# A change to a kernel

A Trainium2 kernel in raw Bass. Each change is traced through the code before it is run; then its result is given, and at the end why.

## The inputs

From the reference program:

~~~python
kernel_name = 'mk_flamingo_gated_d1_seqx_r8_7cd998'
~~~

The reference program's inputs, by name, type and shape:

~~~text
x: float32 [32, 56, 128]
ctx_1024: float32 [32, 1500, 128]
g_xattn: float32 [1]
g_ffn: float32 [1]
L0_xattn_qkv_w: float32 [384, 128]
L0_xattn_qkv_b: float32 [384]
L0_xattn_sa_out_w: float32 [128, 128]
L0_xattn_sa_out_b: float32 [128]
L0_xattn_in_proj_w: float32 [384, 128]
L0_xattn_in_proj_b: float32 [384]
L0_xattn_mha_out_w: float32 [128, 128]
L0_xattn_mha_out_b: float32 [128]
L0_xattn_lin1_w: float32 [512, 128]
L0_xattn_lin1_b: float32 [512]
L0_xattn_lin2_w: float32 [128, 512]
L0_xattn_lin2_b: float32 [128]
L0_xattn_ln1_g: float32 [128]
L0_xattn_ln1_b: float32 [128]
L0_xattn_ln2_g: float32 [128]
L0_xattn_ln2_b: float32 [128]
L0_xattn_ln3_g: float32 [128]
L0_xattn_ln3_b: float32 [128]
L0_ffn_router_w: float32 [4, 128, 4]
L0_ffn_router_b: float32 [4, 4]
L0_ffn_ln_g: float32 [4, 4, 128]
L0_ffn_ln_b: float32 [4, 4, 128]
L0_ffn_w1: float32 [4, 4, 128, 512]
L0_ffn_b1: float32 [4, 4, 512]
L0_ffn_w2: float32 [4, 4, 512, 128]
L0_ffn_b2: float32 [4, 4, 128]
~~~

## The kernel

This version passes the check below. Parts that the changes do not touch are left out, as marked.

~~~python
import concourse.bass as bass
from concourse import mybir
from contextlib import ExitStack
B, NQ, NKEY, C = 32, 56, 1500, 128
HEADS, HD = 8, 16
FF = 512
LAYERS, EXPERTS = 4, 4
TOK = B * NQ
P = 128
TP = PAIR = 2 * NQ
TILES = TOK // TP
KT, KP = 12, 125
QW = HEADS * NQ
STRIPS, SR = 4, 32
GROUPS, GT = 3, 4
KW = NKEY // GROUPS
CB = 8
CW = CB * NQ
CHUNKS = TOK // CW
CT = CW // TP
FT = FF // P
MS = 64.0
SQUARES = 9
COLUMNS = 10 + FT + LAYERS * EXPERTS
ROWS = 3 * P + LAYERS * EXPERTS + 2
EPS = 1e-5
WS = 64.0
def flamingo_block(nc, x, ctx_t, squares, columns, rows, dense, moe_columns, w1, w2, b2, out):
    f32, f16 = mybir.dt.float32, mybir.dt.float16
    ALU, ACT, AX = mybir.AluOpType, mybir.ActivationFunctionType, mybir.AxisListType
    add, sub, mul = ALU.add, ALU.subtract, ALU.mult
    es = ExitStack()
    with es:
        def sb(name, shape, dt=f32):
            return es.enter_context(nc.sbuf_tensor(name, shape, dt))
        def sem(name):
            return es.enter_context(nc.semaphore(name))
# ... lines 38 to 74 left out
        def early(words, dt=f32):
            v = q_region[:, at[0]:at[0] + words]
            at[0] += words
            return v if dt is f32 else v.bitcast(dt)
        k32 = [early(NKEY + 4) for i in range(2)]
        k16 = [early((NKEY + 4) // 2, f16) for i in range(2)]
        v_own = [early(KT * 2 * P).rearrange("p (t h w) -> p t h w", t=KT, h=HEADS) for i in range(2)]
        probs = [early(GT * QW).rearrange("p (s n) -> p s n", s=STRIPS) for i in range(2)]
        t32 = [sb(f"t32_{i}", [P, NKEY]) for i in range(2)]
        t_hi = [sb(f"t_hi{i}", [P, NKEY], f16) for i in range(2)]
        t_gate = sb("t_gate", [P, 1])
        t_lo = [sb(f"t_lo{i}", [P, NKEY], f16) for i in range(2)]
        qo = sb("qo", [P, B, PAIR])
        q16 = [sb(f"q16_{i}", [P, PAIR], f16) for i in range(2)]
        q32 = [sb(f"q32_{i}", [P, PAIR]) for i in range(2)]
        part_max = sb("part_max", [P, STRIPS, GROUPS])
        neg_max = sb("neg_max", [P, STRIPS])
        neg16 = sb("neg16", [P, STRIPS], f16)
        ident16 = sb("ident16", [P, P], f16)
        shift16 = [sb(f"shift16_{i}", [P, PAIR], f16) for i in range(2)]
        o_raw = sb("o_raw", [P, PAIR])
        sums = sb("sums", [P, PAIR])
        inverse = sb("inverse", [P, PAIR])
        w1_raw = sb("w1_raw", [P, EXPERTS, FF])
        w2_raw = sb("w2_raw", [P, EXPERTS * FT, P])
        def region(chunk, words, dt=f32, at=0):
            v = q_region[:, chunk * CB * QW + at:chunk * CB * QW + at + words]
            return v if dt is f32 else v.bitcast(dt)
        EW, HW = EXPERTS * FF // 2, FT * CW
# ... lines 104 to 128 left out
        psum = es.enter_context(nc.psum_tensor("psum", [P, 8, 512], f32))
        bank = [psum[:, i, :] for i in range(8)]
# ... lines 131 to 141 left out
        k_mm, k_done, k16_done, v_mm, v_done = (sem(n) for n in ("k_mm", "k_done", "k16_done", "v_mm", "v_done"))
        max_mm, max_read, neg_found, neg_ready, shift_mm, shift_ready = (
            sem(n) for n in ("max_mm", "max_read", "neg_found", "neg_ready", "shift_mm", "shift_ready"))
# ... lines 145 to 160 left out
        LN_IN, LN_ONE, LN_TWO, LN_THREE, LN_OUTER = range(5)
        LN_SLOT = (0, 1, 0, 1, 2)
        BR = 32
        def chunk(c):
            return slice(CT * c, CT * (c + 1)) if is_int(c) else bass.ds(c * CT, CT)
        def tiles_of(bank_i):
            return bank[bank_i][0:TP, :].rearrange("p (t c) -> p t c", t=CT)
        def units_before(l, g, e):
            return g * EXPERTS + (CHUNKS * EXPERTS * l + e)
# ... lines 170 to 177 left out
        def chained(engine, s, base):
            done = [0]
            def link(ins):
                done[0] += 1
                ins.then_inc(s, 1)
                engine.wait_ge(s, base + done[0])
            return link
        def router_terms(m):
            slot = m % 4
            return e_stds[0:TP, slot, :], lg_biases[0:TP, slot, :, :]
        def routed(m):
            return lg_two[:, m % 2], best_two[:, m % 2], second_two[:, m % 2]
        def follower(l, g):
            if is_int(g, 0):
                return CHUNKS * l + CHUNKS - 1, l, CHUNKS - 1
            if l == LAYERS - 1:
                return None
            return g + (CHUNKS * (l + 1) - 1), l + 1, g - 1
        def late(l, g):
            if l == 0 and g < 2:
                return None
            if is_int(g, 0):
                return follower(l - 1, CHUNKS - 1)
            return follower(l, g - 1)
        def settled(l, g):
            m = CHUNKS * l + g + 1
            return None if m == CHUNKS * LAYERS else (m, m % CHUNKS)
        block = es.enter_context(nc.Block())
        def seq_pairs(engine, step):
            step(0, 0)
            step(1, 1)
# ... lines 209 to 212 left out
            step(B - 1, 1)
        def asked(b):
            c, part = divmod(b - (CB + 1), CB)
            return (c, part) if 0 <= c < CHUNKS - 1 else (None, None)
        ASK_BANK, LAST_BANK = 4, 7
        def dense_bank(c, q):
            return q % 2 if c else (5, 6, 7, 0)[q]
        def dense_back(c):
            return 4 + c % 2
        def is_int(b, v=None):
            return type(b) is int and (v is None or b == v)
        def one(v, b):
            return v[:, b, :] if is_int(b) else v[:, bass.ds(b, 1), :].rearrange("p o w -> p (o w)")
        K_BANKS, V_BANKS, SHIFT_BANK = (7, 7, 6), (7, 7, 7), 5
        M_BANKS = (5, 6) * 6
        MAXES = STRIPS * GROUPS
        PAIRS = MAXES // 2
        @block.sync
        def _(sp):
            x_v = x.rearrange("(t p) c -> p t c", p=TP)
            for c in range(CHUNKS):
                sp.dma_start(x_tm[0:TP, chunk(c), :], x_v[:, chunk(c), :]).then_inc(x_loaded[c], 16)
            for b in range(2):
                sp.dma_start(t32[b][:], ctx_t[b]).then_inc(t_loaded[b], 16)
            sp.dma_start(dense_s[:], dense).then_inc(w_loaded, 16)
            sp.dma_start(moe_columns_s[:], moe_columns).then_inc(moe_loaded, 16)
            sp.dma_start(w1_raw[:], w1[0]).then_inc(w1_loaded, 16)
            sp.dma_start(w2_raw[:], w2[0]).then_inc(w2_loaded, 16)
            for l in range(LAYERS):
                sp.wait_ge(b2_cleared, l + 1)
                for row in (0, BR):
                    sp.dma_start(b2_raw[l][row:row + 1, :], b2[l:l + 1, :]).then_inc(b2_loaded, 16)
            def load_t(b, par):
                sp.wait_ge(t_split, b - 1)
                sp.dma_start(t32[par][:], ctx_t[b] if is_int(b) else ctx_t[bass.ds(b, 1), :, :].rearrange("o p n -> (o p) n")).then_inc(t_loaded[par], 16)
            with sp.Fori(1, B // 2) as i:
                for par in range(2):
                    load_t(i * 2 + par, par)
            for l in range(1, LAYERS):
                sp.wait_ge(w_split, 2 * EXPERTS * l - EXPERTS)
                sp.dma_start(w1_raw[:], w1[l]).then_inc(w1_loaded, 16)
                sp.wait_ge(w_split, 2 * EXPERTS * l)
                sp.dma_start(w2_raw[:], w2[l]).then_inc(w2_loaded, 16)
            out_v = out.rearrange("(t p) c -> p t c", p=TP)
            for g in range(CHUNKS):
                sp.wait_ge(out_ready, g + 1)
                sp.dma_start(out_v[:, chunk(g), :], x_tm[0:TP, chunk(g), :]).then_inc(out_stored, 16)
            sp.wait_ge(out_stored, 16 * CHUNKS)
        @block.gpsimd
        def _(pool):
            steps = [0]
            def step(ins):
                steps[0] += 1
                ins.then_inc(pool_step, 1)
                pool.wait_ge(pool_step, steps[0])
# ... lines 268 to 270 left out
            nc.gpsimd.memset(ones32[:], 1.0).then_inc(consts_made, 1)
            nc.gpsimd.memset(scale_h[:], MS / SR).then_inc(consts_made, 1)
            nc.gpsimd.memset(ones_w[:], 1.0).then_inc(consts_made, 1)
            nc.gpsimd.tensor_copy(ident16[:, :], ident[:, :]).then_inc(consts_made, 1)
            for i in range(2):
                nc.gpsimd.memset(v_own[i][0:KP, :, :, HD:SR], 1.0).then_inc(consts_made, 1)
            for l in range(LAYERS):
                nc.gpsimd.memset(b2_raw[l][:, :], 0.0).then_inc(b2_cleared, 1)
# ... lines 279 to 283 left out
            T = nc.gpsimd.tensor_tensor
            def scale(k, c):
                at = LN_SLOT[k], slice(CT * c, CT * (c + 1))
                pool.wait_ge(var_ready[k], c + 1)
                step(T(ln_scale[0:TP, *at], ln_var[0:TP, *at], neghalf[0:TP, :], ALU.pow))
                T(ln_shift[0:TP, *at], ln_neg[0:TP, *at], ln_scale[0:TP, *at], mul).then_inc(scale_ready[k], 1)
            def t_high(b, par):
                pool.wait_ge(t_loaded[par], 16 * (b // 2 + 1) if is_int(b) else (b - par) * 8 + 16)
                if not (is_int(b) and b < 2):
                    pool.wait_ge(v_mm, (b - 1) * GROUPS)
                T(t_gate[:, :], ones32[:, 0:1], ones32[:, 0:1], mul)
                nc.gpsimd.tensor_scalar(t_hi[par][:, :], t32[par][:, :], ones32[:, 0:1], 1.0, mul, mul).then_inc(t_cast, 1)
            def t_low(b, par):
                pool.wait_ge(t_cast, b + 1)
                T(t_lo[par][:, :], t32[par][:, :], t_hi[par][:, :], sub).then_inc(t_split, 1)
            def key_half(b, par, r):
                pool.wait_ge(k_done, b * GROUPS + (r + 1))
                keys = slice(r * KW, (r + 1) * KW)
                T(k16[par][:, keys], k32[par][:, keys], ones32[:, 0:1].to_broadcast([P, KW]), mul).then_inc(k16_done, 1)
            def query_half(b, par):
                pool.wait_ge(q_done, b // CB + 1 if is_int(b) else CHUNKS)
                nc.gpsimd.tensor_copy(q16[par][:, :], one(qo, b)[:, 0:PAIR]).then_inc(q16_done, 1)
            def query_copy(b, par):
                nc.gpsimd.tensor_copy(q32[par][:, :], one(qo, b)[:, 0:PAIR]).then_inc(q32_done, 1)
            scale(LN_IN, 0)
            scale(LN_IN, 1)
# ... lines 310 to 328 left out
            def residual_bias(c):
                if c == 0:
                    pool.wait_ge(rows_gated, 1)
                    pool.wait_ge(normed[LN_IN], CHUNKS)
                T(x_tm[0:TP, chunk(c), :], x_tm[0:TP, chunk(c), :], b3_row[0:TP, None, :].to_broadcast([TP, CT, P]), add).then_inc(x_biased, 1)
            def divide(b):
                pool.wait_ge(inv_ready, b + 1)
                T(qo[:, b, 0:PAIR], o_raw[:, 0:PAIR], inverse[:, :], mul).then_inc(ctx_done, 1)
            def split_piece(l, k):
                s, e = l % 2, k % EXPERTS
# ... lines 339 to 357 left out
            def sequence(b, par):
                if b < B - 2:
                    t_high(b + 2, par)
                    t_low(b + 2, par)
                    c, part = asked(b)
                    if part == 1:
                        scale(LN_TWO, c)
                    key_half(b + 2, par, 0)
                    query_half(b + 2, par)
                    key_half(b + 2, par, 1)
                    if b:
                        divide(b - 1)
                    key_half(b + 2, par, 2)
                    query_copy(b + 2, par)
                    if b < 2:
                        residual_bias(b)
                else:
                    if b == B - 2:
                        split_ready(0)
                    at = EXPERTS * (b - (B - 2))
                    for k in range(at, at + EXPERTS - 1):
                        split_piece(0, k)
                    divide(b - 1)
                    split_piece(0, at + EXPERTS - 1)
                    residual_bias(b - (B - 2) + 2)
# ... lines 383 to 385 left out
            TS = nc.gpsimd.tensor_scalar
            E_LINKS = 6
# ... lines 388 to 411 left out
            GATE_LINKS = 5
# ... lines 413 to 422 left out
            def weigh_experts(m, g):
# ... lines 424 to 428 left out
                link(T(best[a], best[a], picked[a], add))
                TS(comb_s[a, g, :, :], best[a], 0.5 / WS, None, mul).then_inc(comb_ready, 1)
            pool.wait_ge(w_loaded, 16)
            def first_routing(m):
                normalise_e(m, 0, lambda i: y_tm[0:TP, CT * m + i, :])
# ... lines 434 to 449 left out
            first_routing(3)
            def pieces(l, k0, k1):
                for k in range(k0, k1):
                    split_piece(l + 1, k)
# ... lines 454 to 478 left out
        def _(act):
            for dst, src in fold_loads:
                act.dma_start(dst, src).then_inc(fold_loaded, 16)
            def normalise(k, c, src, dst):
                act.wait_ge(scale_ready[k], c + 1)
                for i in range(CT):
                    t = CT * c + i
                    last = nc.scalar.activation(dst[0:TP, t, :], src(t, i), ACT.Identity, bias=ln_shift[0:TP, LN_SLOT[k], t:t + 1],
                                                scale=ln_scale[0:TP, LN_SLOT[k], t:t + 1])
                last.then_inc(normed[k], 1)
            def gained(c, bank_i, gain, s):
                a = {} if gain is None else {"scale": gain[:, 0:1], "bias": gain[:, 1:2]}
                nc.scalar.activation(f_t[:, c * CW:(c + 1) * CW], bank[bank_i][:, 0:CW], ACT.Identity, **a).then_inc(s, 1)
            def key_copy(b, par, r0=0, r1=GROUPS):
                for r in range(r0, r1):
                    act.wait_ge(k_mm, b * GROUPS + (r + 1))
                    nc.scalar.activation(k32[par][:, r * KW:(r + 1) * KW], bank[K_BANKS[r]][:, 0:KW], ACT.Copy, scale=1.0 / WS).then_inc(k_done, 1)
            def value_copy(b, par, g0=0, g1=GROUPS):
                for g in range(g0, g1):
                    act.wait_ge(v_mm, b * GROUPS + (g + 1))
                    nc.scalar.activation(v_own[par][0:KP, GT * g:GT * (g + 1), :, 0:HD],
                                         bank[V_BANKS[g]][0:KP, :].rearrange("p (t h w) -> p t h w", t=GT, h=HEADS), ACT.Copy, scale=1.0 / WS).then_inc(v_done, 1)
            def input_norm(c):
                normalise(LN_IN, c, lambda t, i: x_tm[0:TP, t, :], y_tm)
            def turned(c):
                act.wait_ge(y_tr, c + 1)
                gained(c, 0, None, y_tr_evac)
            def query_columns(c):
                act.wait_ge(q_mm, c + 1)
                for half in range(2):
                    last = nc.scalar.activation(qo[:, c * CB:(c + 1) * CB, half * NQ:(half + 1) * NQ],
                                                bank[3 + half][:, 0:CW].rearrange("p (b n) -> p b n", b=CB),
                                                ACT.Identity, bias=bq_s[half], scale=HD ** -0.5)
                last.then_inc(q_done, 1)
            def first_norm(c):
                normalise(LN_ONE, c, lambda t, i: z_tm[0:TP, t, :], z_tm)
# ... lines 515 to 517 left out
            turned(1)
            act.wait_ge(fold_loaded, 16 * len(fold_loads))
            nc.scalar.activation(gates, gates, ACT.Tanh).then_inc(gates_done, 1)
            key_copy(0, 0, 0, 1)
# ... lines 522 to 543 left out
            def probabilities(b, g, ring):
                act.wait_ge(score_mm, b * GROUPS + (g + 1))
                if not (is_int(b, 0) and g < 2):
                    act.wait_ge(pv_mm, b * GROUPS + (g - 1))
                nc.scalar.activation(probs[ring][0:KP, :, :], psum[0:KP, 0:STRIPS, 0:QW], ACT.Exp).then_inc(prob_done, 1)
            def copy_sums(b):
                act.wait_ge(pv_mm, b * GROUPS + GROUPS)
                if not is_int(b, 0):
                    act.wait_ge(ctx_done, b)
                nc.scalar.copy(o_raw[:, :], bank[4][:, 0:PAIR]).then_inc(o_copied, 1)
            def tokens_copy(c, bank_i):
                act.wait_ge(ca_back, c + 1)
                nc.scalar.copy(z_tm[0:TP, chunk(c), :], tiles_of(bank_i)).then_inc(ca_copied, 1)
            def second_norm(c):
                normalise(LN_TWO, c, lambda t, i: z_tm[0:TP, t, :], z_tm)
            def second_gained(c, bank_i):
                act.wait_ge(x2_tr, c + 1)
                gained(c, bank_i, ln2_s, x2_tr_evac)
            def dense_hidden(c, q):
                k = c * FT + q
                act.wait_ge(ff1_mm, k + 1)
                nc.scalar.activation(ffh[c][:, q, :], bank[dense_bank(c, q)][:, 0:CW], ACT.Relu, bias=l1b_s[:, q:q + 1]).then_inc(ff1_act, 1)
            def sequence(b, par):
                c, part = asked(b)
                probabilities(b, 0, par)
                if b:
                    copy_sums(b - 1)
                if part == 1:
                    tokens_copy(c, ASK_BANK)
                if part == 3:
                    second_gained(c, ASK_BANK)
                if b < B - 1:
                    value_copy(b + 1, 1 - par, 0, 1)
                probabilities(b, 1, 1 - par)
                if b == B - 1:
                    dense_hidden(0, 0)
                else:
                    value_copy(b + 1, 1 - par, 1, 2)
                    if part == 2:
                        second_norm(c)
                    value_copy(b + 1, 1 - par, 2, 3)
                if b < B - 2:
                    key_copy(b + 2, par, 0, 1)
                probabilities(b, 2, par)
                if b < B - 2:
                    key_copy(b + 2, par, 1, GROUPS)
            for b in range(B):
                sequence(b, b % 2)
            dense_hidden(0, 1)
            dense_hidden(0, 2)
            copy_sums(B - 1)
            nc.scalar.activation(gap[0:TP], gap[0:TP], ACT.Gelu)
            def split_xt(m, g):
                act.wait_ge(xt_mm, m + 1)
                nc.scalar.copy(xt_hi[:, bass.ds(g * CW, CW)], bank[6][:, 0:CW]).then_inc(xthi_done, 1)
            def gate(m):
                act.wait_ge(gap_ready, m + 1)
                nc.scalar.activation(gap[0:TP], gap[0:TP], ACT.Tanh, scale=0.5).then_inc(gate_tanh, 1)
            def bank_tiles(i_bank):
                return lambda t, i: bank[i_bank][0:TP, i * P:(i + 1) * P]
            def third_norm(c):
                normalise(LN_THREE, c, bank_tiles(dense_back(c)), z_tm)
            def outer_norm(c):
                normalise(LN_OUTER, c, lambda t, i: x_tm[0:TP, t, :], y_tm)
# ... lines 608 to 633 left out
                def half(q):
                    act.wait_ge(gelu_done, u * FT + (q + 1))
                    nc.scalar.copy(h_hi[par][:, q, :], h32[par][:, q, :]).then_inc(hhi_done, 1)
# ... lines 637 to 684 left out
        def _(dve):
            steps = [0]
            def step(ins):
                steps[0] += 1
                ins.then_inc(vec_step, 1)
                dve.wait_ge(vec_step, steps[0])
            V = nc.vector
            def variances(k, c, src):
                for i in range(CT):
                    last = V.bn_stats(stats[0:TP, i, :], src(CT * c + i, i))
                step(last)
                for i in range(CT):
                    last = V.bn_aggr(mv[0:TP, i, :], stats[0:TP, i, :])
                step(last)
                at = LN_SLOT[k], slice(CT * c, CT * (c + 1))
                V.tensor_scalar(ln_neg[0:TP, *at], mv[0:TP, :, 0], -1.0, None, mul)
                V.tensor_scalar(ln_var[0:TP, *at], mv[0:TP, :, 1], EPS, None, add).then_inc(var_ready[k], 1)
            def input_statistics(c):
                dve.wait_ge(x_loaded[c], 16)
                variances(LN_IN, c, lambda t, i: x_tm[0:TP, t, :])
            input_statistics(0)
            input_statistics(1)
            input_statistics(2)
            dve.wait_ge(fold_loaded, 16 * len(fold_loads))
            kv = squares_s[:, 5:7, :]
            step(V.tensor_scalar(kv, kv, WS, None, mul))
            step(V.tensor_copy(kv_hi[:], kv))
            V.tensor_tensor(kv_lo[:], kv, kv_hi[:], sub).then_inc(kv_split, 1)
            dve.wait_ge(folds_mm, 1)
# ... lines 714 to 717 left out
            V.tensor_copy(rw_sum[:].rearrange("p l e -> p (l e)"), bank[3][:, 260:276])
            step(V.tensor_scalar(rw_s, rw_s, WS, None, mul))
            step(V.tensor_copy(rw_hi[:], rw_s))
            V.tensor_tensor(rw_lo[:], rw_s, rw_hi[:], sub).then_inc(folds_done, 1)
            dve.wait_ge(folds_done, 2)
            input_statistics(3)
            def maximum(b, j):
                dve.wait_ge(max_mm, b * MAXES + (2 * j + 2))
                r, st = divmod(2 * j, STRIPS)
                V.tensor_reduce(out=part_max[0:PAIR, st:st + 2, r], in_=psum[0:PAIR, 5:7, 0:KW], axis=AX.X, op=ALU.max).then_inc(max_read, 1)
            def shift(b, par):
                dve.wait_ge(max_read, b * PAIRS + PAIRS)
                V.tensor_reduce(out=neg_max[0:PAIR, :], in_=part_max[0:PAIR, :, :], axis=AX.X, op=ALU.max, negate=True).then_inc(neg_found, 1)
                dve.wait_ge(neg_found, b + 1)
                V.tensor_scalar(neg16[0:PAIR, :], neg_max[0:PAIR, :], 1.0 / MS, None, mul).then_inc(neg_ready, 1)
                dve.wait_ge(shift_mm, b + 1)
                V.tensor_copy(shift16[par][:, :], bank[SHIFT_BANK][:, 0:PAIR]).then_inc(shift_ready, 1)
            def copy_b1(l, bank_i):
                dve.wait_ge(b1_mm, l + 1)
                V.tensor_copy(b1_rows[:, :], bank[bank_i][:, :]).then_inc(b1_copied, 1)
            def fold_b1(l, bank_i, at=256):
                dve.wait_ge(b1_turned, l + 1)
                turned = bank[bank_i][:, at:at + EXPERTS * FT].rearrange("p (q e) -> p e q", q=FT)
                V.tensor_tensor(b1_fold[l % 2][:].rearrange("p (e q) -> p e q", e=EXPERTS), turned,
                                b1_s[:, l, :].rearrange("p (e q) -> p e q", e=EXPERTS), add).then_inc(b1_done, 1)
            def attended(c):
                z = z_tm[0:TP, chunk(c), :]
                dve.wait_ge(normed[LN_IN], c + 1)
                if c < 2:
                    step(V.tensor_tensor(z, y_tm[0:TP, chunk(c), :], sa_bias[0:TP, None, :].to_broadcast([TP, CT, P]), add))
                dve.wait_ge(sa_mm, c + 1)
                V.tensor_tensor(z, tiles_of(1), z if c < 2 else y_tm[0:TP, chunk(c), :], add).then_inc(sa_added, 1)
            def first_statistics(c):
                dve.wait_ge(sa_added, c + 1)
                variances(LN_ONE, c, lambda t, i: z_tm[0:TP, t, :])
            def first_gained(c):
                dve.wait_ge(z_tr, c + 1)
                V.tensor_scalar(f_t[:, c * CW:(c + 1) * CW], bank[2][:, 0:CW], ln1_s[:, 0:1], ln1_s[:, 1:2], mul, add).then_inc(z_tr_evac, 1)
# ... lines 756 to 781 left out
            own_sums = [HD + i % HD for i in range(SR)]
            def gather_sums(b):
                dve.wait_ge(o_copied, b + 1)
                V.stream_shuffle(sums[:, :], o_raw[:, :], own_sums).then_inc(sums_ready, 1)
            def invert_sums(b):
                dve.wait_ge(sums_ready, b + 1)
                if b:
                    dve.wait_ge(ctx_done, b)
                V.reciprocal(inverse[:, :], sums[:, :]).then_inc(inv_ready, 1)
            def to_residual(c, bank_i, bias, s):
                V.scalar_tensor_tensor(out=f_t[:, c * CW:(c + 1) * CW], in0=bank[bank_i][:, 0:CW], scalar=bias[:, 0:1],
                                       in1=f_t[:, c * CW:(c + 1) * CW], op0=add, op1=add).then_inc(s, 1)
            def asked_residual(c, bank_i):
                dve.wait_ge(ca_mm, c + 1)
                to_residual(c, bank_i, ca_bias, ca_added)
            def tile_statistics(c):
                dve.wait_ge(ca_copied, c + 1)
                for i in range(CT):
                    last = V.bn_stats(stats[0:TP, i, :], z_tm[0:TP, CT * c + i, :])
                step(last)
            def token_variances(k, c):
                for i in range(CT):
                    last = V.bn_aggr(mv[0:TP, i, :], stats[0:TP, i, :])
                step(last)
                at = LN_SLOT[k], slice(CT * c, CT * (c + 1))
                V.tensor_scalar(ln_neg[0:TP, *at], mv[0:TP, :, 0], -1.0, None, mul)
                V.tensor_scalar(ln_var[0:TP, *at], mv[0:TP, :, 1], EPS, None, add).then_inc(var_ready[k], 1)
            def sequence(b, par):
                more = b < B - 1
                c, part = asked(b)
                for j in range(PAIRS):
                    if more:
                        maximum(b + 1, j)
                    if j == 1:
                        if part == 0:
                            asked_residual(c, ASK_BANK)
                        if part == 1:
                            tile_statistics(c)
                    if b and j == 2:
                        gather_sums(b - 1)
                    if part == 1 and j == 3:
                        token_variances(LN_TWO, c)
                    if b and j == 4:
                        invert_sums(b - 1)
                if more:
                    shift(b + 1, 1 - par)
            def output_bias(l):
                if l == 0:
                    dve.wait_ge(b2_loaded, 16 * 2 * LAYERS)
                rows = slice(0, P)
                step(V.tensor_scalar(b2_raw[l][rows, :], b2_raw[l][rows, :], WS, None, mul))
                step(V.tensor_copy(b2_parts[l][rows, :], b2_raw[l][rows, :]))
                V.tensor_tensor(b2_parts[l][BR:BR + 1, :], b2_raw[l][BR:BR + 1, :], b2_parts[l][BR:BR + 1, :], sub).then_inc(b2_ready, 1)
# ... lines 835 to 840 left out
            def bank_tiles(i_bank):
                return lambda t, i: bank[i_bank][0:TP, i * P:(i + 1) * P]
            def outer_residual(c):
                dve.wait_ge(normed[LN_THREE], c + 1)
                z, xc = z_tm[0:TP, chunk(c), :], x_tm[0:TP, chunk(c), :]
                step(V.tensor_tensor(z, z, g3_row[0:TP, None, :].to_broadcast([TP, CT, P]), mul))
                dve.wait_ge(x_biased, c + 1)
                step(V.tensor_tensor(xc, xc, z, add))
                variances(LN_OUTER, c, lambda t, i: x_tm[0:TP, t, :])
            def e_statistics(m, src):
                if not is_int(m, 0):
                    dve.wait_ge(e_normed, m)
                for i in range(CT):
                    last = V.bn_stats(e_stats_s[0:TP, i, :], src(i))
                last.then_inc(e_stats, 1)
            def split_xt(m, g):
                dve.wait_ge(xthi_done, m + 1)
                V.tensor_tensor(xt_lo[:, bass.ds(g * CW, CW)], bank[6][:, 0:CW], xt_hi[:, bass.ds(g * CW, CW)], sub).then_inc(xtlo_done, 1)
            RANK_LINKS = 5
# ... lines 860 to 883 left out
            def dense_residual(c):
                dve.wait_ge(ff2_mm, c + 1)
                to_residual(c, 2 + c % 2, l2b_s, ff2_added)
            def third_variances(c):
                dve.wait_ge(ff_back, c + 1)
                variances(LN_THREE, c, bank_tiles(dense_back(c)))
            def routing_statistics(c):
                dve.wait_ge(normed[LN_OUTER], c + 1)
                e_statistics(c, lambda i: y_tm[0:TP, CT * c + i, :])
# ... lines 893 to 909 left out
            def low_parts(l, g, e):
                u, par = units_before(l, g, e), e % 2
                for q in range(FT):
                    dve.wait_ge(hhi_done, u * FT + (q + 1))
                    V.tensor_tensor(h_lo[par][:, q, :], h32[par][:, q, :], h_hi[par][:, q, :], sub).then_inc(hlo_done, 1)
# ... lines 915 to 933 left out
            def finish(g):
                V.scalar_tensor_tensor(out=x_tm[0:TP, chunk(g), :], in0=y_grp[0:TP],
                                       scalar=gates[0:TP, 1:2], in1=x_tm[0:TP, chunk(g), :], op0=mul, op1=add).then_inc(out_ready, 1)
# ... lines 937 to 1002 left out
        def _(pe):
            def mm(dst, lhs, rhs, start=True, stop=True):
                return nc.tensor.matmul(dst, lhs, rhs, start=start, stop=stop)
            pe.wait_ge(fold_loaded, 16 * len(fold_loads))
            pe.wait_ge(consts_made, 6)
            mm(bank[3][:, 0:128], sa_wv_s, sa_wot_s)
# ... lines 1009 to 1012 left out
            def to_features(c, src, bank_i, s):
                for i in range(CT):
                    last = nc.tensor.transpose(bank[bank_i][:, i * TP:(i + 1) * TP], src[0:TP, CT * c + i, :], ident[0:TP, 0:TP])
                last.then_inc(s, 1)
            def to_tokens(c, bank_i, s):
                for i in range(CT):
                    t = CT * c + i
                    last = nc.tensor.transpose(bank[bank_i][0:TP, i * P:(i + 1) * P], f_t[:, t * TP:(t + 1) * TP], ident[:])
                last.then_inc(s, 1)
            def queries(c):
                if c == 0:
                    pe.wait_ge(folds_done, 2)
                else:
                    pe.wait_ge(q_done, c)
                for half in range(2):
                    last = mm(bank[3 + half][:, 0:CW], wq_s[half], f_t[:, c * CW:(c + 1) * CW])
                last.then_inc(q_mm, 1)
            def key_rows(b, par, r):
                if r == 0:
                    pe.wait_ge(t_split, b + 1)
                dst, keys = bank[K_BANKS[r]][:, 0:KW], slice(r * KW, (r + 1) * KW)
                mm(dst, kv_hi[:, 0, :], t_hi[par][:, keys], True, False)
                mm(dst, kv_hi[:, 0, :], t_lo[par][:, keys], False, False)
                mm(dst, kv_lo[:, 0, :], t_hi[par][:, keys], False, True).then_inc(k_mm, 1)
            def value_tiles(b, par, g, i0=0, i1=GT):
                for i in range(i0, i1):
                    t = GT * g + i
                    dst, keys = bank[V_BANKS[g]][0:KP, i * P:(i + 1) * P], slice(t * KP, (t + 1) * KP)
                    mm(dst, t_hi[par][:, keys], kv_hi[:, 1, :], True, False)
                    mm(dst, t_hi[par][:, keys], kv_lo[:, 1, :], False, False)
                    last = mm(dst, t_lo[par][:, keys], kv_hi[:, 1, :], False, True)
                if i1 == GT:
                    last.then_inc(v_mm, 1)
            def maximum(b, par, k):
                r, st = divmod(k, STRIPS)
                rows = slice(st * SR, (st + 1) * SR)
                if k == 0:
                    pe.wait_ge(q16_done, b + 1)
                if st == 0:
                    pe.wait_ge(k16_done, b * GROUPS + (r + 1))
                mm(bank[M_BANKS[k]][0:PAIR, 0:KW], q16[par][rows, :], k16[par][rows, r * KW:(r + 1) * KW]).then_inc(max_mm, 1)
            def spread_shift(b):
                pe.wait_ge(neg_ready, b + 1)
                for st in range(STRIPS):
                    last = mm(bank[SHIFT_BANK][st * SR:(st + 1) * SR, 0:PAIR], neg16[0:PAIR, st:st + 1].to_broadcast([PAIR, SR]),
                              ident16[0:PAIR, 0:PAIR])
                last.then_inc(shift_mm, 1)
            def scores(b, par, g):
                if g == 0:
                    pe.wait_ge(q32_done, b + 1)
                    pe.wait_ge(shift_ready, b + 1)
                if not (is_int(b, 0) and g == 0):
                    pe.wait_ge(prob_done, b * GROUPS + g)
                for st in range(STRIPS):
                    rows = slice(st * SR, (st + 1) * SR)
                    nc.tensor.matmul(bank[st][0:KP, 0:QW].rearrange("p (t n) -> p t n", t=GT), scale_h[rows, 0:KP],
                                     shift16[par][rows, None, :].to_broadcast([SR, GT, PAIR]), start=True, stop=False)
                for i in range(GT):
                    t = GT * g + i
                    for st in range(STRIPS):
                        rows = slice(st * SR, (st + 1) * SR)
                        last = mm(bank[st][0:KP, i * PAIR:(i + 1) * PAIR], k32[par][rows, t * KP:(t + 1) * KP],
                                  q32[par][rows, :], False, i == GT - 1)
                last.then_inc(score_mm, 1)
            def weighted(b, par, g, ring, i0=0, i1=GT):
                if i0 == 0:
                    pe.wait_ge(prob_done, b * GROUPS + (g + 1))
                    if g == 0:
                        pe.wait_ge(v_done, b * GROUPS + GROUPS)
                        if not is_int(b, 0):
                            pe.wait_ge(o_copied, b)
                for i in range(i0, i1):
                    t = GT * g + i
                    for half in range(2):
                        for st in range(STRIPS):
                            last = nc.tensor.matmul(bank[4][st * SR:(st + 1) * SR, half * NQ:(half + 1) * NQ], v_own[par][0:KP, t, 2 * st + half, :],
                                                    probs[ring][0:KP, st, i * PAIR + half * NQ:i * PAIR + (half + 1) * NQ],
                                                    start=t == 0 and half == 0, stop=t == KT - 1, skip_group_check=True)
                if i1 == GT:
                    last.then_inc(pv_mm, 1)
# ... lines 1093 to 1100 left out
            def fold_b1_columns(l, bank_i, at=256):
                pe.wait_ge(b1_copied, l + 1)
                for q in range(FT):
                    dst = bank[bank_i][:, at + q * EXPERTS:at + (q + 1) * EXPERTS]
                    last = mm(dst, b1_rows[:, q * P:(q + 1) * P], ident[:, :].rearrange("p (e r) -> p e r", e=EXPERTS)[:, :, 0:1])
                last.then_inc(b1_turned, 1)
            def turn_input(c):
                pe.wait_ge(normed[LN_IN], c + 1)
                if c:
                    pe.wait_ge(y_tr_evac, c)
                to_features(c, y_tm, 0, y_tr)
# ... lines 1112 to 1124 left out
            def turn_first(c):
                pe.wait_ge(normed[LN_ONE], c + 1)
                if c:
                    pe.wait_ge(z_tr_evac, c)
                to_features(c, z_tm, 2, z_tr)
            def ask(c):
                pe.wait_ge(z_tr_evac, c + 1)
                queries(c)
            def first_maxima(k):
                if k:
                    pe.wait_ge(max_read, k // 2)
                else:
                    pe.wait_ge(k_done, GROUPS)
                maximum(0, 0, k)
                maximum(0, 0, k + 1)
            def first_values(g):
                pe.wait_ge(k_done, 2) if g == 0 else pe.wait_ge(v_done, g)
                value_tiles(0, 0, g)
            turn_input(0)
            turn_input(1)
            attend_self(0)
            pe.wait_ge(kv_split, 1)
            key_rows(0, 0, 0)
            attend_self(1)
            pe.wait_ge(k_done, 1)
            key_rows(0, 0, 1)
            key_rows(0, 0, 2)
# ... lines 1152 to 1167 left out
            turn_first(2)
            pe.wait_ge(v_done, GROUPS)
            key_rows(1, 1, 0)
            first_maxima(6)
            ask(2)
            first_maxima(8)
            turn_first(3)
            pe.wait_ge(k_done, GROUPS + 1)
            key_rows(1, 1, 1)
            fold_b1_columns(0, 0)
# ... lines 1178 to 1183 left out
            def project(c, bank_i):
                pe.wait_ge(ctx_done, (c + 1) * CB)
                for k in range(2):
                    last = mm(bank[bank_i][:, 0:CW], wo_s[k], qo[:, c * CB:(c + 1) * CB, k * NQ:(k + 1) * NQ], k == 0, k == 1)
                last.then_inc(ca_mm, 1)
            def asked_tokens(c, bank_i):
                pe.wait_ge(ca_added, c + 1)
                to_tokens(c, bank_i, ca_back)
            def asked_features(c, bank_i):
                pe.wait_ge(normed[LN_TWO], c + 1)
                to_features(c, z_tm, bank_i, x2_tr)
            def dense_rows(c, q):
                k = c * FT + q
                if q == 0:
                    if c == 0:
                        pe.wait_ge(w_loaded, 16)
                    pe.wait_ge(x2_tr_evac, c + 1)
                if k == 4:
                    pe.wait_ge(ff1_act, 4)
                if k >= 6:
                    pe.wait_ge(ff1_act, k - 1)
                mm(bank[dense_bank(c, q)][:, 0:CW], l1_s[:, q * P:(q + 1) * P], f_t[:, c * CW:(c + 1) * CW]).then_inc(ff1_mm, 1)
# ... lines 1206 to 1212 left out
            def dense_tokens(c):
                pe.wait_ge(ff2_added, c + 1)
                if c == 0:
                    pe.wait_ge(o_copied, B)
                if c >= 2:
                    pe.wait_ge(normed[LN_THREE], c - 1)
                to_tokens(c, dense_back(c), ff_back)
            def sequence(b, par):
                more, keys = not is_int(b, B - 1), not (is_int(b) and b >= B - 2)
                def maxima(k):
                    if k == 0:
                        pe.wait_ge(k_done, b * GROUPS + 2 * GROUPS)
                    else:
                        pe.wait_ge(max_read, (b + 1) * PAIRS + k // 2)
                    maximum(b + 1, 1 - par, k)
                    maximum(b + 1, 1 - par, k + 1)
                scores(b, par, 0)
                if more:
                    maxima(0)
                if not is_int(b, 0):
                    weighted(b - 1, 1 - par, 2, 1 - par)
                if more:
                    value_tiles(b + 1, 1 - par, 0, 0, 2)
                    maxima(2)
                    c, part = asked(b)
                    if part == 0:
                        pe.wait_ge(o_copied, b)
                        project(c, ASK_BANK)
                    if part == 1:
                        pe.wait_ge(o_copied, b)
                        asked_tokens(c, ASK_BANK)
                    if part == 3:
                        pe.wait_ge(o_copied, b)
                        asked_features(c, ASK_BANK)
                    value_tiles(b + 1, 1 - par, 0, 2, 4)
                else:
                    dense_rows(0, 0)
                scores(b, par, 1)
                if more:
                    maxima(4)
                    pe.wait_ge(v_done, b * GROUPS + (GROUPS + 1))
                    value_tiles(b + 1, 1 - par, 1)
                    c, part = asked(b)
                    if part == 0:
                        pe.wait_ge(ca_added, c + 1)
                    if part == 1:
                        pe.wait_ge(ca_copied, c + 1)
                    if part == 3:
                        pe.wait_ge(x2_tr_evac, c + 1)
                weighted(b, par, 0, par, 0, 2)
                if more:
                    maxima(6)
                weighted(b, par, 0, par, 2, 4)
                if not more:
                    dense_rows(0, 1)
                if more:
                    pe.wait_ge(v_done, b * GROUPS + (GROUPS + 2))
                    value_tiles(b + 1, 1 - par, 2)
                    maxima(8)
                scores(b, par, 2)
                if keys:
                    pe.wait_ge(v_done, b * GROUPS + 2 * GROUPS)
                    key_rows(b + 2, par, 0)
                if more:
                    maxima(10)
                weighted(b, par, 1, 1 - par)
                if not more:
                    dense_rows(0, 2)
                if keys:
                    pe.wait_ge(k_done, b * GROUPS + (2 * GROUPS + 1))
                    key_rows(b + 2, par, 1)
                if more:
                    spread_shift(b + 1)
                if keys:
                    key_rows(b + 2, par, 2)
            for b in range(B):
                sequence(b, b % 2)
            weighted(B - 1, 1, 2, 1)
            def transposes_e(m, g):
                pe.wait_ge(e_normed, m + 1)
                if not is_int(m, 0):
# ... lines 1294 to 1335 left out
            def hidden(l, g, e):
# ... lines 1337 to 1340 left out
                for q in range(FT):
# ... lines 1342 to 1345 left out
                    mm(dst, w1_hi[s][:, w], xt_lo[:, toks], False, False)
                    mm(dst, w1_lo[s][:, w], xt_hi[:, toks], False, True).then_inc(hid_mm, 1)
            def output(l, g, e):
                u, s, par = units_before(l, g, e), l % 2, e % 2
# ... lines 1350 to 1414 left out
_OUT = (B, NQ, C)
def kernel(**inputs):
# ... lines 1417 to 1424 left out
    def own_heads(w, half):
        keep = _np.arange(C) // HD % 2 == half
        return _np.where(keep, w, _np.zeros_like(w))
    def own_rows(half):
        w, at = _np.zeros((P, C), out_w.dtype), out_w.T.reshape(4, 2, HD, C)
        for st in range(4):
            w[32 * st:32 * st + HD] = at[st, half]
        return w
# ... lines 1433 to 1456 left out
    for name, v in layout.items():
        v = _np.ascontiguousarray(v)
        arrays[f"in_{name}"] = v
        args.append(nc.dram_tensor(f"in_{name}", v.shape, _mybir.dt.from_np(v.dtype), kind="ExternalInput").ap())
    args.append(nc.dram_tensor("out", (TOK, C), _mybir.dt.float32, kind="ExternalOutput").ap())
# ... lines 1462 to 1465 left out
~~~

## The check

Each version is built for the chip and then run in the instruction-level simulator with its race detector on. The run must end, and the outputs must be finite and agree with the reference within bounds. A version can fail by a data race, a semaphore race, a deadlock, NaN or inf, wrong values, a read of memory that it has not written, or a refusal by the build. The simulator fills memory that was never written with NaN and refuses most reads of bytes that still belong to an earlier tile.

## Change 1, to the kernel above

~~~diff
--- before.py
+++ after.py
@@ -87,7 +87,7 @@
         qo = sb("qo", [P, B, PAIR])
         q16 = [sb(f"q16_{i}", [P, PAIR], f16) for i in range(2)]
         q32 = [sb(f"q32_{i}", [P, PAIR]) for i in range(2)]
-        part_max = sb("part_max", [P, STRIPS, GROUPS])
+        part_max = sb("part_max", [P, STRIPS, GROUPS + 1])
         neg_max = sb("neg_max", [P, STRIPS])
         neg16 = sb("neg16", [P, STRIPS], f16)
         ident16 = sb("ident16", [P, P], f16)
@@ -223,10 +223,16 @@
             return type(b) is int and (v is None or b == v)
         def one(v, b):
             return v[:, b, :] if is_int(b) else v[:, bass.ds(b, 1), :].rearrange("p o w -> p (o w)")
-        K_BANKS, V_BANKS, SHIFT_BANK = (7, 7, 6), (7, 7, 7), 5
-        M_BANKS = (5, 6) * 6
-        MAXES = STRIPS * GROUPS
-        PAIRS = MAXES // 2
+        V_BANKS, SHIFT_BANK, MAX_BANK = (7, 7, 7), 5, 5
+        def key_banks(b):
+            return (7, 7, 6) if b < 2 else (7, 6, 7)
+        def max_pieces(b):
+            if b == 0:
+                return [(st, r, r * KW, (r + 1) * KW) for r in range(GROUPS) for st in (0, 2)]
+            return [(0, 0, 0, 330), (2, 0, 0, 500), (0, 1, 330, 660), (2, 1, 500, 1000),
+                    (0, 3, 990, 1500), (0, 2, 660, 990), (2, 2, 1000, 1500)]
+        def pieces_until(b):
+            return 0 if b == 0 else len(max_pieces(0)) + (b - 1) * len(max_pieces(1))
         @block.sync
         def _(sp):
             x_v = x.rearrange("(t p) c -> p t c", p=TP)
@@ -492,7 +498,7 @@
             def key_copy(b, par, r0=0, r1=GROUPS):
                 for r in range(r0, r1):
                     act.wait_ge(k_mm, b * GROUPS + (r + 1))
-                    nc.scalar.activation(k32[par][:, r * KW:(r + 1) * KW], bank[K_BANKS[r]][:, 0:KW], ACT.Copy, scale=1.0 / WS).then_inc(k_done, 1)
+                    nc.scalar.activation(k32[par][:, r * KW:(r + 1) * KW], bank[key_banks(b)[r]][:, 0:KW], ACT.Copy, scale=1.0 / WS).then_inc(k_done, 1)
             def value_copy(b, par, g0=0, g1=GROUPS):
                 for g in range(g0, g1):
                     act.wait_ge(v_mm, b * GROUPS + (g + 1))
@@ -568,12 +574,12 @@
                 probabilities(b, 0, par)
                 if b:
                     copy_sums(b - 1)
+                if b < B - 1:
+                    value_copy(b + 1, 1 - par, 0, 1)
                 if part == 1:
                     tokens_copy(c, ASK_BANK)
                 if part == 3:
                     second_gained(c, ASK_BANK)
-                if b < B - 1:
-                    value_copy(b + 1, 1 - par, 0, 1)
                 probabilities(b, 1, 1 - par)
                 if b == B - 1:
                     dense_hidden(0, 0)
@@ -582,11 +588,9 @@
                     if part == 2:
                         second_norm(c)
                     value_copy(b + 1, 1 - par, 2, 3)
-                if b < B - 2:
-                    key_copy(b + 2, par, 0, 1)
                 probabilities(b, 2, par)
                 if b < B - 2:
-                    key_copy(b + 2, par, 1, GROUPS)
+                    key_copy(b + 2, par)
             for b in range(B):
                 sequence(b, b % 2)
             dense_hidden(0, 1)
@@ -702,6 +706,7 @@
             def input_statistics(c):
                 dve.wait_ge(x_loaded[c], 16)
                 variances(LN_IN, c, lambda t, i: x_tm[0:TP, t, :])
+            step(V.memset(part_max[:], -3.0e38))
             input_statistics(0)
             input_statistics(1)
             input_statistics(2)
@@ -722,11 +727,12 @@
             dve.wait_ge(folds_done, 2)
             input_statistics(3)
             def maximum(b, j):
-                dve.wait_ge(max_mm, b * MAXES + (2 * j + 2))
-                r, st = divmod(2 * j, STRIPS)
-                V.tensor_reduce(out=part_max[0:PAIR, st:st + 2, r], in_=psum[0:PAIR, 5:7, 0:KW], axis=AX.X, op=ALU.max).then_inc(max_read, 1)
+                st, slot, k0, k1 = max_pieces(b)[j]
+                dve.wait_ge(max_mm, 2 * (pieces_until(b) + j + 1))
+                V.tensor_reduce(out=part_max[0:PAIR, st:st + 2, slot], in_=psum[0:PAIR, MAX_BANK:MAX_BANK + 2, 0:k1 - k0],
+                                axis=AX.X, op=ALU.max).then_inc(max_read, 1)
             def shift(b, par):
-                dve.wait_ge(max_read, b * PAIRS + PAIRS)
+                dve.wait_ge(max_read, pieces_until(b + 1))
                 V.tensor_reduce(out=neg_max[0:PAIR, :], in_=part_max[0:PAIR, :, :], axis=AX.X, op=ALU.max, negate=True).then_inc(neg_found, 1)
                 dve.wait_ge(neg_found, b + 1)
                 V.tensor_scalar(neg16[0:PAIR, :], neg_max[0:PAIR, :], 1.0 / MS, None, mul).then_inc(neg_ready, 1)
@@ -809,20 +815,20 @@
             def sequence(b, par):
                 more = b < B - 1
                 c, part = asked(b)
-                for j in range(PAIRS):
+                for j in range(len(max_pieces(1))):
                     if more:
                         maximum(b + 1, j)
-                    if j == 1:
+                    if b and j == 1:
+                        gather_sums(b - 1)
+                    if j == 2:
                         if part == 0:
                             asked_residual(c, ASK_BANK)
                         if part == 1:
                             tile_statistics(c)
-                    if b and j == 2:
-                        gather_sums(b - 1)
-                    if part == 1 and j == 3:
+                    if b and j == 3:
+                        invert_sums(b - 1)
+                    if part == 1 and j == 4:
                         token_variances(LN_TWO, c)
-                    if b and j == 4:
-                        invert_sums(b - 1)
                 if more:
                     shift(b + 1, 1 - par)
             def output_bias(l):
@@ -1030,7 +1036,7 @@
             def key_rows(b, par, r):
                 if r == 0:
                     pe.wait_ge(t_split, b + 1)
-                dst, keys = bank[K_BANKS[r]][:, 0:KW], slice(r * KW, (r + 1) * KW)
+                dst, keys = bank[key_banks(b)[r]][:, 0:KW], slice(r * KW, (r + 1) * KW)
                 mm(dst, kv_hi[:, 0, :], t_hi[par][:, keys], True, False)
                 mm(dst, kv_hi[:, 0, :], t_lo[par][:, keys], False, False)
                 mm(dst, kv_lo[:, 0, :], t_hi[par][:, keys], False, True).then_inc(k_mm, 1)
@@ -1043,14 +1049,16 @@
                     last = mm(dst, t_lo[par][:, keys], kv_hi[:, 1, :], False, True)
                 if i1 == GT:
                     last.then_inc(v_mm, 1)
-            def maximum(b, par, k):
-                r, st = divmod(k, STRIPS)
-                rows = slice(st * SR, (st + 1) * SR)
-                if k == 0:
+            def maxima(b, par, j):
+                st, slot, k0, k1 = max_pieces(b)[j]
+                if j:
+                    pe.wait_ge(max_read, pieces_until(b) + j)
+                else:
                     pe.wait_ge(q16_done, b + 1)
-                if st == 0:
-                    pe.wait_ge(k16_done, b * GROUPS + (r + 1))
-                mm(bank[M_BANKS[k]][0:PAIR, 0:KW], q16[par][rows, :], k16[par][rows, r * KW:(r + 1) * KW]).then_inc(max_mm, 1)
+                pe.wait_ge(k16_done, b * GROUPS + (k1 + KW - 1) // KW)
+                for i in range(2):
+                    rows = slice((st + i) * SR, (st + i + 1) * SR)
+                    mm(bank[MAX_BANK + i][0:PAIR, 0:k1 - k0], q16[par][rows, :], k16[par][rows, k0:k1]).then_inc(max_mm, 1)
             def spread_shift(b):
                 pe.wait_ge(neg_ready, b + 1)
                 for st in range(STRIPS):
@@ -1131,12 +1139,9 @@
                 pe.wait_ge(z_tr_evac, c + 1)
                 queries(c)
             def first_maxima(k):
-                if k:
-                    pe.wait_ge(max_read, k // 2)
-                else:
+                if k == 0:
                     pe.wait_ge(k_done, GROUPS)
-                maximum(0, 0, k)
-                maximum(0, 0, k + 1)
+                maxima(0, 0, k // 2)
             def first_values(g):
                 pe.wait_ge(k_done, 2) if g == 0 else pe.wait_ge(v_done, g)
                 value_tiles(0, 0, g)
@@ -1219,22 +1224,24 @@
                 to_tokens(c, dense_back(c), ff_back)
             def sequence(b, par):
                 more, keys = not is_int(b, B - 1), not (is_int(b) and b >= B - 2)
-                def maxima(k):
-                    if k == 0:
-                        pe.wait_ge(k_done, b * GROUPS + 2 * GROUPS)
-                    else:
-                        pe.wait_ge(max_read, (b + 1) * PAIRS + k // 2)
-                    maximum(b + 1, 1 - par, k)
-                    maximum(b + 1, 1 - par, k + 1)
+                def next_maxima(j):
+                    if j == 0:
+                        pe.wait_ge(k_done, (b + 1) * GROUPS + (2 if b else GROUPS))
+                    maxima(b + 1, 1 - par, j)
+                c, part = asked(b)
+                if more and b:
+                    next_maxima(0)
                 scores(b, par, 0)
                 if more:
-                    maxima(0)
-                if not is_int(b, 0):
+                    next_maxima(1 if b else 0)
+                if b:
                     weighted(b - 1, 1 - par, 2, 1 - par)
                 if more:
+                    pe.wait_ge(k_done, (b + 2) * GROUPS)
                     value_tiles(b + 1, 1 - par, 0, 0, 2)
-                    maxima(2)
-                    c, part = asked(b)
+                    if not b:
+                        next_maxima(1)
+                    value_tiles(b + 1, 1 - par, 0, 2, 4)
                     if part == 0:
                         pe.wait_ge(o_copied, b)
                         project(c, ASK_BANK)
@@ -1244,46 +1251,44 @@
                     if part == 3:
                         pe.wait_ge(o_copied, b)
                         asked_features(c, ASK_BANK)
-                    value_tiles(b + 1, 1 - par, 0, 2, 4)
+                    next_maxima(2)
                 else:
                     dense_rows(0, 0)
                 scores(b, par, 1)
                 if more:
-                    maxima(4)
+                    next_maxima(3)
                     pe.wait_ge(v_done, b * GROUPS + (GROUPS + 1))
                     value_tiles(b + 1, 1 - par, 1)
-                    c, part = asked(b)
                     if part == 0:
                         pe.wait_ge(ca_added, c + 1)
                     if part == 1:
                         pe.wait_ge(ca_copied, c + 1)
                     if part == 3:
                         pe.wait_ge(x2_tr_evac, c + 1)
-                weighted(b, par, 0, par, 0, 2)
-                if more:
-                    maxima(6)
-                weighted(b, par, 0, par, 2, 4)
+                weighted(b, par, 0, par)
                 if not more:
                     dense_rows(0, 1)
                 if more:
+                    next_maxima(4)
                     pe.wait_ge(v_done, b * GROUPS + (GROUPS + 2))
                     value_tiles(b + 1, 1 - par, 2)
-                    maxima(8)
+                    next_maxima(5)
                 scores(b, par, 2)
+                if more:
+                    next_maxima(6)
                 if keys:
                     pe.wait_ge(v_done, b * GROUPS + 2 * GROUPS)
                     key_rows(b + 2, par, 0)
-                if more:
-                    maxima(10)
                 weighted(b, par, 1, 1 - par)
                 if not more:
                     dense_rows(0, 2)
                 if keys:
-                    pe.wait_ge(k_done, b * GROUPS + (2 * GROUPS + 1))
+                    pe.wait_ge(max_read, pieces_until(b + 2))
                     key_rows(b + 2, par, 1)
                 if more:
                     spread_shift(b + 1)
                 if keys:
+                    pe.wait_ge(k_done, b * GROUPS + (2 * GROUPS + 1))
                     key_rows(b + 2, par, 2)
             for b in range(B):
                 sequence(b, b % 2)
~~~

### Trace

1. Hunks in order.
- `part_max` grows to [P, 4, 4], which is 16 bytes more per partition.
- `K_BANKS`, `M_BANKS`, `MAXES` and `PAIRS` go. `MAX_BANK = 5`, `key_banks`, `max_pieces` and `pieces_until` come.
- ACT: `key_copy` uses `key_banks(b)`. In `sequence`, `value_copy(b + 1, .., 0, 1)` moves above `tokens_copy`, and all three key copies come after `probabilities(b, 2, par)`.
- DVE: a memset of `part_max`; `maximum` and `shift` count by pieces; seven pieces per trip, with gather, invert and the asked steps moved.
- PE: `key_rows` uses the new banks; `maxima` replaces `maximum`; `first_maxima` and `sequence` are rewritten. `next_maxima(0)` is moved in front of `scores(b, par, 0)` for b > 0.

2. Do the pieces cover all the keys and fit a bank? For b >= 1, strips 0 and 1 take 0:330, 330:660, 660:990 and 990:1500 in slots 0, 1, 2, 3. Strips 2 and 3 take 0:500, 500:1000 and 1000:1500 in slots 0, 1, 2. The widest is 510 fp32, inside the 512-column bank. Slot 3 of strips 2 and 3, and every slot 3 at b = 0, holds -3.0e38 from `step(V.memset(part_max[:], -3.0e38))`, which waits on its own increment. The maximum is right and nothing unwritten is read.

3. Counts. `pieces_until` gives 0, 6, 13, 20 for b = 0..3 and 6 + 30·7 = 216 for b = 31. PE raises `max_mm` twice per piece, and DVE waits for `2 * (pieces_until(b) + j + 1)`: 2 for the first piece, 14 for b = 1, j = 0, and 446 for b = 31, j = 6. `shift(b)` waits `pieces_until(b + 1)`: 6, 13, .., 223. These agree. The `first_maxima` calls that are printed use `k // 2`, so 6 and 8 become pieces 3 and 4. The DVE calls for b = 0 are left out.

4. Cast keys. `(k1 + KW - 1) // KW` gives 1, 1, 2, 2, 3, 2, 3 for the seven pieces, so each reads only ranges that `key_half` has finished. For b = 1, next trip 2, the first piece waits `k16_done` at 7, which is range 0 of item 2. This closes.

5. Bank 7 and bank 6 under the new key layout, b = 0 in PE `sequence`. `key_rows(2, 0, 0)` to bank 7 waits `v_done` at 6. `key_rows(2, 0, 1)` to bank 6 waits `max_read` at `pieces_until(2)` = 13, so the last maximum of item 1 has been read. `key_rows(2, 0, 2)` to bank 7 waits `k_done` at 7, so range 0 has been copied out. In trip 1, `value_tiles` waits `k_done` at 9 before reusing bank 7. All reuse of banks 6 and 7 is ordered.

6. Bank 5 between the shift and the first new piece. `SHIFT_BANK` and `MAX_BANK` are both 5. For trip b = 0, PE runs `spread_shift(1)` with `last.then_inc(shift_mm, 1)`, then `key_rows(2, 0, 2)`. Trip 1 then begins with `next_maxima(0)`, before `scores(1, 1, 0)`. On DVE, `shift(1, 1)` runs `dve.wait_ge(shift_mm, b + 1)` and then `V.tensor_copy(shift16[par][:, :], bank[SHIFT_BANK][:, 0:PAIR]).then_inc(shift_ready, 1)`. That reads bank 5, columns 0:112, all partitions. The first piece of item 2 writes bank 5, partitions 0:112, columns 0:330. Which wait puts that write after the read?

7. The waits ahead of that matmul, one by one.
- `pe.wait_ge(k_done, (b + 1) * GROUPS + 2)` is 8: ACT has copied ranges 0 and 1 of item 2. ACT reaches them after `probabilities(0, 2, 0)`, and item 0's scores needed `shift_ready` at 1 only.
- `q16_done` at 3: Pool `query_half(2, 0)` waits `q_done`, nothing of this shift.
- `k16_done` at 7: Pool `key_half(2, 0, 0)` waits `k_done` at 7; Pool's earlier `t_high` and `t_low` wait on loads, `v_mm` and `t_cast`.
- `max_read` is waited only `if j:`; the 13 waited before `key_rows(2, 0, 1)` covers the pieces of item 1, all of which precede `shift(1)` on DVE.
- `neg_ready` at 2, before `spread_shift(1)`, precedes the copy too.
- `key_rows(2, 0, 2)` waits `k_done` at 7, again only ACT.

The wait that would order the pair is `pe.wait_ge(shift_ready, b + 1)`, value 2, and it stands inside `scores(1, 1, 0)`, now after the matmul. In the version before, `scores` came before `maxima(0)`, so that wait covered the write.

8. Does PE's own program order help? PE finishes its own matmuls in order, which orders `spread_shift(1)` before the new piece, but says nothing of DVE's read. The three 500-column matmuls of `key_rows(2, 0, 2)` may give the copy time, yet that is duration and not a semaphore. The Trainium skill's PSUM page says a TensorE write and a VectorE read in one bank and quadrant at once collide, with no arbitration by the hardware. Here even the bytes overlap. The pair is unordered from b = 1 and again on each trip to b = 30: at b = 10 the first piece waits `k_done` 35, `q16_done` 12 and `k16_done` 34, again none of them after `shift_ready` 11.

9. Trip 0 and trip 31. In trip 0, `next_maxima(0)` follows `scores(0, 0, 0)`, which waits `shift_ready` at 1, so it is safe. In trip 31 `more` is false, so no piece is issued.

10. Deadlock. At part 0, DVE's `asked_residual` comes after `maximum(.., 2)`; PE issues `project` and then `next_maxima(2)` before it waits `ca_added`. At part 1, ACT now copies the values first, and PE issues all of `value_tiles(.., 0)` before `asked_tokens`. `gather_sums` at j == 1 waits `o_copied`, fed by `weighted(b - 1, .., 2, ..)`, which PE issues after piece 1. Piece 1 waits for `max_read` of piece 0 and for nothing of that `gather_sums`. No cycle is found.

11. Operands and space. The two-bank reduce has one PSUM input, and the growth is small, so the build gives no concern. Coverage and counts are sound, so wrong values do not come first. The certain fault is the missing order between DVE's `shift16` copy from bank 5 and PE's first maximum piece for the following item, first at trip 1. The forecast is that the race detector reports a data race on PSUM bank 5.

Verdict before the run: it fails with a data race (chance of passing: 5 in 100).

### Result

The version failed with a data race.

~~~text
PsumBankConflict: PSUM bank conflict (core 0): PE WRITE(psum) and the earlier DVE READ(psum) both use PSUM bank 5, partitions 0-31, and nothing orders them: the earlier instruction is DVE instruction #125 and engine PE is only synchronized with DVE instructions through #124.
Prior Instruction I-3942 : DVE TensorCopy wait:S[shift_mm]>=2 out=[dt.float16@shift16_1_set:[[112, 128], [1, 112]]] in=[dt.float32@psum_set+2560:[[4096, 128], [1, 112]]]  update:S[shift_ready]++1
Current Instruction I-6678 :  PE Matmult wait:S[k16_done]>=7 out=[dt.float32@psum_set+2560:[[4096, 112], [1, 330]]] in=[dt.float16@q_region_set+6016:[[28672, 32], [1, 330]], dt.float16@q16_0_set:[[112, 32], [1, 112]]] start_tensor_calc=True stop_tensor_calc=True tile_size=(32, 128) tile_position=(0, 0)  update:S[max_mm]++1
~~~

## Trying a fix

Steps 6 to 8 found this: DVE #125 is the `shift16_1` copy (`shift_mm` at 2), and the PE matmul (`k16_done` at 7) is item 2's first piece. A repair can put `shift_ready` at `b + 1` before that piece; adding it in `next_maxima` keeps the early piece.

~~~diff
--- before.py
+++ after.py
@@ -1228,4 +1228,5 @@
                     if j == 0:
                         pe.wait_ge(k_done, (b + 1) * GROUPS + (2 if b else GROUPS))
+                        pe.wait_ge(shift_ready, b + 1)
                     maxima(b + 1, 1 - par, j)
                 c, part = asked(b)
~~~

`shift_ready` at `b + 1` is raised by the very copy out of bank 5, so the piece follows the read on every trip. `scores` waits for the same value directly after, and `shift(b)` needs only pieces of item b and `spread_shift(b)`, already issued, so no cycle arises. Banks 6 and 7 look ordered by `k_done`, `v_done` and `max_read`. What remains is a second fault in later trips or in lines left out. Chance of passing: 88 in 100.

The patched version passed the check.

The pass confirms that `pe.wait_ge(shift_ready, b + 1)` closes the reported race and that no second fault shows in the simulator; the patched version was not run on a chip. It cures the fault. It gives up the overlap of the early piece with the shift copy, but keeps that piece ahead of the score matmuls. In trip 0 the wait is already met. The wait could equally stand in `sequence`, before the early `next_maxima(0)`.

## Why change 1 failed

Where another engine still reads a PSUM bank, PE may write the same bank and quadrant only behind a wait that orders the write after the read; PE's own program order supplies none. Before the change, the `shift_ready` wait inside `scores` did this for the first maxima issued after it.

The chip is exposed too (not run): by the Trainium skill's PSUM page, such an overlap raises `PSUM_COLLISION`, and the reader mostly gets wrong data. Whether the two overlap in time depends on the schedule.

The trace in hindsight. Step 7 decided it by listing the waits ahead of the early matmul and locating the `shift_ready` wait inside `scores`; step 6 had named the exact pair, down to columns 0:112 and 0:330.

Step 3 left the DVE calls of item 0 open, since those lines are left out. The patched version's pass bears out, for the simulator, those calls and the findings of steps 3 to 5 and 10 on counts, bank order and deadlock.

To carry over. When PE work is moved ahead of a block in a raw Bass kernel, list the waits inside that block and check whether one of them ordered the moved PSUM write after another engine's read or write of the same bank and quadrant.
